# Initial semaphore credits for buffer-free waits in the three looped phases, and the store-completion wait moved to the issuing queue

A Trainium2 kernel in raw Bass, reviewed for correctness before it was run.

## The reference

~~~python
import numpy as np
import jax
import jax.numpy as jnp
def _softmax(x, axis=-1):
    return jax.nn.softmax(x, axis=axis)
def _gelu(x):
    return jax.nn.gelu(x, approximate=True)
def _silu(x):
    return jax.nn.silu(x)
def _sigmoid(x):
    return jax.nn.sigmoid(x)
def _layernorm(x, axis=-1, eps=1e-05):
    m = jnp.mean(x, axis=axis, keepdims=True)
    v = jnp.var(x, axis=axis, keepdims=True)
    return (x - m) / jnp.sqrt(v + eps)
def _scatter_add(tgt, idx, src, axis=0):
    return tgt.at[idx].add(src)
def _segment_sum(src, seg, n):
    return jax.ops.segment_sum(src, seg, n)
kernel_name = 'mk_adj_preln_d2_adj_r2_1968fb'
def setup_inputs(seed: int=0):
    np.random.seed(seed)
    _w = jnp.asarray
    def _rec_inputs():
        import jax
        import jax.numpy as jnp
        _gk = jax.random.key(seed)
        x = -0.0005207 + 1.001 * jax.random.normal(jax.random.fold_in(_gk, 1), (8192, 128), jnp.float32)
        _a = jax.random.bernoulli(jax.random.fold_in(_gk, 2), 0.000976562, (8192, 8192))
        adj = _a.astype(jnp.int32)
        return (x, adj)
    x, adj = _rec_inputs()
    def _L0_gnn_setup():
        import jax, jax.numpy as jnp
        import numpy as np
        N, D = (4096, 128)
        NEG_BIG = -9000000000000000.0
        key = jax.random.key(seed)
        k1, k2, k3 = jax.random.split(key, 3)
        h = jax.random.normal(k1, (N, D), dtype=jnp.float32)
        adj = jax.random.randint(k2, (N, N), 0, 2, dtype=jnp.int32)
        bound = np.sqrt(6.0 / (2 * D + 1)).astype(np.float32)
        a = jax.random.uniform(k3, (2 * D, 1), dtype=jnp.float32, minval=-bound, maxval=bound)
        return {'h': h, 'adj': adj, 'a': a}
    _L0_gnn_all = _L0_gnn_setup()
    _L0_gnn_in = {k: v for k, v in _L0_gnn_all.items() if k in ('a',)}
    del _L0_gnn_all
    def _L1_gnn_setup():
        import jax, jax.numpy as jnp
        import numpy as np
        N = 4096
        IN_F = 128
        OUT_F = 128
        key = jax.random.key(seed)
        k_v, k_adj, k1, k2, k3, kb = jax.random.split(key, 6)
        stdv = 1.0 / np.sqrt(OUT_F)
        V = jax.random.normal(k_v, (N, IN_F), dtype=jnp.float32)
        adj = jax.random.randint(k_adj, (N, N), 0, 4, dtype=jnp.int32)
        w1 = jax.random.uniform(k1, (IN_F, OUT_F), jnp.float32, -stdv, stdv)
        w2 = jax.random.uniform(k2, (IN_F, OUT_F), jnp.float32, -stdv, stdv)
        w3 = jax.random.uniform(k3, (IN_F, OUT_F), jnp.float32, -stdv, stdv)
        bias = jax.random.uniform(kb, (OUT_F,), jnp.float32, -stdv, stdv)
        return {'V': V, 'adj': adj, 'w1': w1, 'w2': w2, 'w3': w3, 'bias': bias}
    _L1_gnn_all = _L1_gnn_setup()
    _L1_gnn_in = {k: v for k, v in _L1_gnn_all.items() if k in ('w1', 'w2', 'w3', 'bias')}
    del _L1_gnn_all
    return {'x': x, 'adj': adj, 'L0_gnn_a': _L0_gnn_in['a'], 'L1_gnn_w1': _L1_gnn_in['w1'], 'L1_gnn_w2': _L1_gnn_in['w2'], 'L1_gnn_w3': _L1_gnn_in['w3'], 'L1_gnn_bias': _L1_gnn_in['bias']}
def reference(x, adj, L0_gnn_a, L1_gnn_w1, L1_gnn_w2, L1_gnn_w3, L1_gnn_bias):
    import jax
    import jax.numpy as jnp
    def _L0_gnn_ref(h, adj, a):
        import jax, jax.numpy as jnp
        import numpy as np
        N, D = (4096, 128)
        NEG_BIG = -9000000000000000.0
        d = h.shape[1]
        h1 = h @ a[:d]
        h2 = h @ a[d:]
        e = jax.nn.leaky_relu(h1 + h2.T, negative_slope=0.01)
        attention = jnp.where(adj > 0, e, NEG_BIG)
        attention = jax.nn.softmax(attention, axis=1)
        return attention @ h
    def _L1_gnn_ref(V, adj, w1, w2, w3, bias):
        import jax, jax.numpy as jnp
        import numpy as np
        N = 4096
        IN_F = 128
        OUT_F = 128
        o1 = jnp.matmul((adj == 1).astype(jnp.float32), jnp.matmul(V, w1))
        o2 = jnp.matmul((adj == 2).astype(jnp.float32), jnp.matmul(V, w2))
        o3 = jnp.matmul((adj == 3).astype(jnp.float32), jnp.matmul(V, w3))
        return o1 + o2 + o3 + bias
    h = jnp.maximum(_layernorm(x, axis=-1), 0.0)
    x = x + _L0_gnn_ref(h, adj, L0_gnn_a)
    h = jnp.maximum(_layernorm(x, axis=-1), 0.0)
    x = x + _L1_gnn_ref(h, adj, L1_gnn_w1, L1_gnn_w2, L1_gnn_w3, L1_gnn_bias)
    return x
_drawn_inputs = setup_inputs
def setup_inputs(seed=0):
    import zlib
    import numpy as np
    out = dict(_drawn_inputs(seed))
    spreads = {}
    factors = {}
    for name, (base, spread) in spreads.items():
        noise = np.random.default_rng([zlib.crc32(name.encode()), seed]).standard_normal(out[name].shape)
        drawn = base * np.exp(spread * noise) if base else spread * noise
        out[name] = jnp.asarray(drawn.astype(out[name].dtype))
    for name, factor in factors.items():
        out[name] = (out[name] * factor).astype(out[name].dtype)
    return out
~~~

## The kernel before

This version passed the check below.

~~~python
from contextlib import ExitStack
import concourse.bass as bass
from concourse import mybir
P = 128
N = 8192
D = 128
NT = N // P
WB = 1024
NB = N // WB
TB = WB // P
NPAIR = NT // 2
D1 = D + 1
CH = 4
NCH = NT // CH
LC = 16
NLC = NT // LC
EPS = 1e-5
SLOPE = 0.01
LOW = -3.0e38
F32 = mybir.dt.float32
I32 = mybir.dt.int32
ALU = mybir.AluOpType
ACT = mybir.ActivationFunctionType
AX = mybir.AxisListType.X
class Phase:
    def __init__(self, nc, name):
        self.nc, self.name, self.ctx = nc, name, ExitStack()
    def __enter__(self):
        self.ctx.__enter__()
        return self
    def __exit__(self, *a):
        return self.ctx.__exit__(*a)
    def sb(self, name, shape, dt=F32):
        return self.ctx.enter_context(self.nc.sbuf_tensor(f"{self.name}_{name}", shape, dt))
    def ps(self, name, shape, dt=F32):
        return self.ctx.enter_context(self.nc.psum_tensor(f"{self.name}_{name}", shape, dt))
    def sem(self, name):
        return self.ctx.enter_context(self.nc.semaphore(f"{self.name}_{name}"))
def constants(nc, ph):
    ident = ph.sb("ident", [P, P])
    ones = ph.sb("ones", [P, P])
    cleared, made, filled = ph.sem("cleared"), ph.sem("made"), ph.sem("filled")
    with nc.Block() as block:
        @block.gpsimd
        def _(pool):
            nc.gpsimd.memset(ident[:, :], 0.0).then_inc(cleared, 1)
            pool.wait_ge(cleared, 1)
            nc.gpsimd.affine_select(out=ident[:, :], in_=ident[:, :], compare_op=ALU.not_equal, fill=1.0,
                                    base=0, pattern=[[-1, P]], channel_multiplier=1).then_inc(made, 1)
            pool.wait_ge(made, 1)
        @block.vector
        def _(dve):
            nc.vector.memset(ones[:, :], 1.0).then_inc(filled, 1)
            dve.wait_ge(filled, 1)
    return ident, ones
def normalise(nc, ph, block, src, h, on_pe, on_act, on_dve):
    xs = ph.sb("xs", [P, NT, D])
    sq = ph.sb("sq", [P, 2, LC, D])
    total, mean, var, std, rstd = (ph.sb(n, [P, NT]) for n in ("total", "mean", "var", "std", "rstd"))
    loaded = [ph.sem(f"loaded{c}") for c in range(NLC)]
    summed, averaged, centred, squared, ssq, biased, rooted, inverted, normed = (
        ph.sem(n) for n in ("summed", "averaged", "centred", "squared", "ssq", "biased", "rooted",
                            "inverted", "normed"))
    tiles = src.rearrange("(t p) d -> p t d", p=P)
    def span(c):
        return slice(c * LC, (c + 1) * LC)
    def wide(col, c):
        return col[:, span(c)].unsqueeze(2).to_broadcast([P, LC, D])
    @block.sync
    def _(sp):
        for c in range(NLC):
            sp.dma_start(xs[:, span(c), :], tiles[:, span(c), :]).then_inc(loaded[c], 16)
    @block.scalar
    def _(act):
        for c in range(NLC):
            act.wait_ge(centred, c + 1)
            if c >= 2:
                act.wait_ge(ssq, c - 1)
            nc.scalar.activation(sq[:, c % 2], xs[:, span(c), :], ACT.Square).then_inc(squared, 1)
        act.wait_ge(biased, 1)
        nc.scalar.activation(std[:, :], var[:, :], ACT.Sqrt).then_inc(rooted, 1)
        on_act(act, normed)
    @block.vector
    def _(dve):
        for c in range(NLC):
            dve.wait_ge(loaded[c], 16)
            nc.vector.reduce_sum(total[:, span(c)], xs[:, span(c), :], AX).then_inc(summed, 1)
            dve.wait_ge(summed, c + 1)
            nc.vector.tensor_scalar(mean[:, span(c)], total[:, span(c)], 1.0 / D, None,
                                    ALU.mult).then_inc(averaged, 1)
            dve.wait_ge(averaged, c + 1)
            nc.vector.tensor_tensor(xs[:, span(c), :], xs[:, span(c), :], wide(mean, c),
                                    ALU.subtract).then_inc(centred, 1)
        for c in range(NLC):
            dve.wait_ge(squared, c + 1)
            nc.vector.reduce_sum(total[:, span(c)], sq[:, c % 2], AX).then_inc(ssq, 1)
        dve.wait_ge(ssq, NLC)
        nc.vector.tensor_scalar(var[:, :], total[:, :], 1.0 / D, EPS, ALU.mult, ALU.add).then_inc(biased, 1)
        dve.wait_ge(rooted, 1)
        nc.vector.reciprocal(rstd[:, :], std[:, :]).then_inc(inverted, 1)
        dve.wait_ge(inverted, 1)
        dve.wait_ge(centred, NLC)
        for c in range(NLC):
            nc.vector.scalar_tensor_tensor(out=h[:, span(c), 0:D], in0=xs[:, span(c), :], scalar=0.0,
                                           in1=wide(rstd, c), op0=ALU.max, op1=ALU.mult).then_inc(normed, 1)
        on_dve(dve, normed)
    @block.tensor
    def _(pe):
        on_pe(pe, normed)
def scores_phase(nc, ident, ones, x, a2, h, h1c, h2c, h1b, mean_h):
    with Phase(nc, "sc") as ph:
        aw = ph.sb("aw", [D, 2])
        a1w = ph.sb("a1w", [D, P])
        nth = ph.sb("nth", [P, P])
        hT = ph.sb("hT", [D, 2, CH * P])
        pT = ph.ps("pT", [D, 2, CH * P])
        pH = ph.ps("pH", [P, 2, 512])
        pB = ph.ps("pB", [P, 2, CH * P])
        pM = ph.ps("pM", [P, 512])
        a_in, a_wide, turned, hT_ready, projected, spread, taken, copied, averaged_h = (
            ph.sem(n) for n in ("a_in", "a_wide", "turned", "hT_ready", "projected", "spread", "taken",
                                "copied", "averaged_h"))
        mean_out = ph.sem("mean_out")
        with nc.Block() as block:
            def on_pe(pe, normed):
                pe.wait_ge(a_wide, 3)
                for k in range(NCH + 1):
                    if k < NCH:
                        pe.wait_ge(normed, k * CH // LC + 1)
                        if k >= 2:
                            pe.wait_ge(hT_ready, k - 1)
                        for t in range(CH):
                            last = nc.tensor.transpose(pT[:, k % 2, t * P:(t + 1) * P],
                                                       h[:, k * CH + t, 0:D], ident[:, :])
                        last.then_inc(turned, 1)
                        for t in range(CH):
                            n = k * CH + t
                            last = nc.tensor.matmul(pM[:, 0:D], nth[:, :], h[:, n, 0:D],
                                                    start=(n == 0), stop=(n == NT - 1))
                    if k == NCH - 1:
                        last.then_inc(averaged_h, 1)
                    if k >= 1:
                        c = k - 1
                        pe.wait_ge(hT_ready, c + 1)
                        if c >= 2:
                            pe.wait_ge(taken, c - 1)
                            pe.wait_ge(copied, c - 1)
                        for t in range(CH):
                            last = nc.tensor.matmul(pH[:, c % 2, 2 * t:2 * t + 2],
                                                    hT[:, c % 2, t * P:(t + 1) * P], aw[:, :],
                                                    start=True, stop=True)
                        last.then_inc(projected, 1)
                        nc.tensor.matmul(pB[:, c % 2, :], a1w[:, :], hT[:, c % 2, :],
                                         start=True, stop=True).then_inc(spread, 1)
            def on_act(act, normed):
                for k in range(NCH + 1):
                    if k < NCH:
                        act.wait_ge(turned, k + 1)
                        if k >= 2:
                            act.wait_ge(spread, k - 1)
                        nc.scalar.activation(hT[:, k % 2, :], pT[:, k % 2, :], ACT.Copy).then_inc(hT_ready, 1)
                    if k >= 1:
                        act.wait_ge(spread, k)
                        nc.scalar.activation(h1b[:, (k - 1) * CH * P:k * CH * P], pB[:, (k - 1) % 2, :],
                                             ACT.Copy).then_inc(copied, 1)
            def on_dve(dve, normed):
                nc.vector.memset(h[:, :, D:D1], 1.0).then_inc(mean_out, 1)
                for c in range(NCH):
                    dve.wait_ge(projected, c + 1)
                    got = pH[:, c % 2, 0:2 * CH].rearrange("p (t k) -> p t k", k=2)
                    nc.vector.tensor_copy(h1c[:, c * CH:(c + 1) * CH], got[:, :, 0])
                    nc.vector.tensor_copy(h2c[:, c * CH:(c + 1) * CH], got[:, :, 1]).then_inc(taken, 1)
                dve.wait_ge(averaged_h, 1)
                nc.vector.tensor_copy(mean_h[:, :], pM[:, 0:D]).then_inc(mean_out, 1)
                dve.wait_ge(mean_out, 2)
                dve.wait_ge(taken, NCH)
            @block.gpsimd
            def _(pool):
                pool.dma_start(aw[:, :], a2).then_inc(a_in, 16)
                pool.wait_ge(a_in, 16)
                nc.gpsimd.tensor_scalar(a1w[:, :], ones[:, :], aw[:, 0:1], None, ALU.mult).then_inc(a_wide, 1)
                nc.gpsimd.memset(nth[:, :], 1.0 / N).then_inc(a_wide, 2)
            normalise(nc, ph, block, x, h, on_pe, on_act, on_dve)
def general_maxima(nc, ident, ones, adjT, h1c, h2c, mb):
    with Phase(nc, "mx") as ph:
        adj = ph.sb("adj", [P, 2, WB], I32)
        off = ph.sb("off", [P, 2, WB])
        best = ph.sb("best", [P, WB])
        top = ph.sb("top", [P, NT])
        s = ph.sb("s", [P, NT])
        m = ph.sb("m", [P, NT])
        diag = ph.sb("diag", [P, 2, P])
        pR = ph.ps("pR", [P, TB, 128])
        pD = ph.ps("pD", [P, 2, 512])
        adj_in = [ph.sem(f"adj_in{b}") for b in range(2)]
        adj_used = [ph.sem(f"adj_used{b}") for b in range(2)]
        best_set, turned, topped, m_ready = (
            ph.sem(n) for n in ("best_set", "turned", "topped", "m_ready"))
        diag_ready = [ph.sem(f"diag_ready{b}") for b in range(2)]
        diag_used = [ph.sem(f"diag_used{b}") for b in range(2)]
        row_out = [ph.sem(f"row_out{b}") for b in range(2)]
        with nc.Block() as block:
            @block.sync
            def _(sp):
                with sp.Fori(0, NB) as i:
                    with sp.Fori(0, NPAIR) as q:
                        for b in range(2):
                            sp.wait_ge(adj_used[b], i * NPAIR + q)
                            sp.dma_start(adj[:, b, :], adjT[bass.ds((q * 2 + b) * P, P), bass.ds(i * WB, WB)]
                                         ).then_inc(adj_in[b], 16)
            @block.vector
            def _(dve):
                with dve.Fori(0, NB) as i:
                    dve.wait_ge(turned, i)
                    nc.vector.memset(best[:, :], LOW).then_inc(best_set, 1)
                    with dve.Fori(0, NPAIR) as q:
                        for b in range(2):
                            dve.wait_ge(adj_in[b], (i * NPAIR + q + 1) * 16)
                            nc.vector.tensor_scalar(off[:, b, :], adj[:, b, :], 0.0, LOW, ALU.is_le,
                                                    ALU.mult).then_inc(adj_used[b], 1)
                            dve.wait_ge(adj_used[b], i * NPAIR + q + 1)
                            dve.wait_ge(best_set, i * (2 * NPAIR + 1) + q * 2 + b + 1)
                            nc.vector.scalar_tensor_tensor(
                                out=best[:, :], in0=off[:, b, :], scalar=h2c[:, bass.ds(q * 2 + b, 1)],
                                in1=best[:, :], op0=ALU.add, op1=ALU.max).then_inc(best_set, 1)
                    dve.wait_ge(turned, i + 1)
                    nc.vector.reduce_max(top[:, bass.ds(i * TB, TB)], pR[:, :, :], AX).then_inc(topped, 1)
                dve.wait_ge(topped, NB)
                nc.vector.tensor_tensor(s[:, :], h1c[:, :], top[:, :], ALU.add).then_inc(m_ready, 1)
                dve.wait_ge(m_ready, 1)
                nc.vector.scalar_tensor_tensor(out=m[:, :], in0=s[:, :], scalar=SLOPE, in1=s[:, :],
                                               op0=ALU.mult, op1=ALU.max).then_inc(m_ready, 1)
                dve.wait_ge(m_ready, 2)
                with dve.Fori(0, NPAIR) as q:
                    for b in range(2):
                        dve.wait_ge(diag_used[b], q)
                        nc.vector.tensor_scalar(diag[:, b, :], ident[:, :], m[:, bass.ds(q * 2 + b, 1)], None,
                                                ALU.mult).then_inc(diag_ready[b], 1)
            @block.tensor
            def _(pe):
                with pe.Fori(0, NB) as i:
                    pe.wait_ge(best_set, (i + 1) * (2 * NPAIR + 1))
                    pe.wait_ge(topped, i)
                    for t in range(TB):
                        last = nc.tensor.transpose(pR[:, t, :], best[:, t * P:(t + 1) * P], ident[:, :])
                    last.then_inc(turned, 1)
                with pe.Fori(0, NPAIR) as q:
                    for b in range(2):
                        pe.wait_ge(diag_ready[b], q + 1)
                        pe.wait_ge(row_out[b], q)
                        nc.tensor.matmul(pD[:, b, 0:P], ones[:, :], diag[:, b, :], start=True,
                                         stop=True).then_inc(diag_used[b], 1)
            @block.scalar
            def _(act):
                with act.Fori(0, NPAIR) as q:
                    for b in range(2):
                        act.wait_ge(diag_used[b], q + 1)
                        nc.scalar.activation(mb[:, bass.ds((q * 2 + b) * P, P)], pD[:, b, 0:P],
                                             ACT.Copy).then_inc(row_out[b], 1)
def general_attention(nc, x, adjT, h, h2c, h1b, mb, mean_h, x1):
    with Phase(nc, "at") as ph:
        adj = ph.sb("adj", [P, 2, WB], I32)
        z = ph.sb("z", [P, 2, WB])
        e = ph.sb("e", [P, 2, WB])
        dd = ph.sb("dd", [P, 2, WB])
        below = ph.sb("below", [P, 2, WB])
        w = ph.sb("w", [P, 2, WB])
        pw = ph.sb("pw", [P, 2, WB])
        acc = ph.ps("acc", [P, TB, 512])
        num = ph.sb("num", [P, TB, D1])
        alone, den, inv = (ph.sb(n, [P, TB]) for n in ("alone", "den", "inv"))
        part = ph.sb("part", [P, TB, D])
        mh = ph.sb("mh", [P, TB, D])
        xin = ph.sb("xin", [P, TB, D])
        adj_in = [ph.sem(f"adj_in{b}") for b in range(2)]
        w_ready = [ph.sem(f"w_ready{b}") for b in range(2)]
        d_ready = [ph.sem(f"d_ready{b}") for b in range(2)]
        b_ready = [ph.sem(f"b_ready{b}") for b in range(2)]
        p_ready = [ph.sem(f"p_ready{b}") for b in range(2)]
        p_used = [ph.sem(f"p_used{b}") for b in range(2)]
        z_ready, e_ready, drained, fin, x_in, x_out = (
            ph.sem(n) for n in ("z_ready", "e_ready", "drained", "fin", "x_in", "x_out"))
        FIN = 7
        xt = x.rearrange("(i t p) d -> i p t d", p=P, t=TB)
        x1t = x1.rearrange("(i t p) d -> i p t d", p=P, t=TB)
        with nc.Block() as block:
            @block.sync
            def _(sp):
                with sp.Fori(0, NB) as i:
                    with sp.Fori(0, NPAIR) as q:
                        for b in range(2):
                            sp.wait_ge(p_ready[b], i * NPAIR + q)
                            sp.dma_start(adj[:, b, :], adjT[bass.ds((q * 2 + b) * P, P), bass.ds(i * WB, WB)]
                                         ).then_inc(adj_in[b], 16)
            @block.scalar
            def _(act):
                with act.Fori(0, NB) as i:
                    act.wait_ge(fin, i * FIN)
                    act.dma_start(xin[:, :, :], xt[bass.ds(i, 1), :, :, :].squeeze(0)).then_inc(x_in, 16)
                    with act.Fori(0, NPAIR) as q:
                        for b in range(2):
                            n = i * NPAIR + q
                            act.wait_ge(d_ready[b], n + 1)
                            nc.scalar.activation(below[:, b, :], dd[:, b, :], ACT.Relu,
                                                 scale=-1.0).then_inc(b_ready[b], 1)
                            act.wait_ge(b_ready[b], n + 1)
                            act.wait_ge(p_ready[b], n)
                            nc.scalar.activation(w[:, b, :], below[:, b, :], ACT.Exp,
                                                 scale=-1.0).then_inc(w_ready[b], 1)
                    act.wait_ge(fin, (i + 1) * FIN)
                    act.dma_start(x1t[bass.ds(i, 1), :, :, :].squeeze(0), part[:, :, :]).then_inc(x_out, 16)
                act.wait_ge(x_out, NB * 16)
            @block.vector
            def _(dve):
                with dve.Fori(0, NB) as i:
                    with dve.Fori(0, NPAIR) as q:
                        for b in range(2):
                            n = i * NPAIR + q
                            cols = bass.ds(i * WB, WB)
                            nc.vector.tensor_scalar(z[:, b, :], h1b[:, cols], h2c[:, bass.ds(q * 2 + b, 1)], None,
                                                    ALU.add).then_inc(z_ready, 1)
                            dve.wait_ge(z_ready, n * 2 + b + 1)
                            nc.vector.scalar_tensor_tensor(out=e[:, b, :], in0=z[:, b, :], scalar=SLOPE,
                                                           in1=z[:, b, :], op0=ALU.mult,
                                                           op1=ALU.max).then_inc(e_ready, 1)
                            dve.wait_ge(e_ready, n * 2 + b + 1)
                            dve.wait_ge(b_ready[b], n)
                            nc.vector.tensor_tensor(dd[:, b, :], e[:, b, :], mb[:, cols],
                                                    ALU.subtract).then_inc(d_ready[b], 1)
                        for b in range(2):
                            n = i * NPAIR + q
                            dve.wait_ge(w_ready[b], n + 1)
                            dve.wait_ge(adj_in[b], (n + 1) * 16)
                            dve.wait_ge(p_used[b], n)
                            nc.vector.scalar_tensor_tensor(out=pw[:, b, :], in0=adj[:, b, :], scalar=0.0,
                                                           in1=w[:, b, :], op0=ALU.is_gt,
                                                           op1=ALU.mult).then_inc(p_ready[b], 1)
                    dve.wait_ge(p_used[1], (i + 1) * NPAIR)
                    nc.vector.tensor_copy(num[:, :, :], acc[:, :, 0:D1]).then_inc(drained, 1)
                    dve.wait_ge(drained, i + 1)
                    nc.vector.tensor_scalar(alone[:, :], num[:, :, D], 0.0, None, ALU.is_equal).then_inc(fin, 1)
                    dve.wait_ge(fin, i * FIN + 1)
                    nc.vector.tensor_tensor(den[:, :], num[:, :, D], alone[:, :], ALU.add).then_inc(fin, 1)
                    dve.wait_ge(fin, i * FIN + 2)
                    nc.vector.reciprocal(inv[:, :], den[:, :]).then_inc(fin, 1)
                    dve.wait_ge(fin, i * FIN + 3)
                    dve.wait_ge(x_out, i * 16)
                    nc.vector.tensor_tensor(part[:, :, :], num[:, :, 0:D],
                                            inv[:, :].unsqueeze(2).to_broadcast([P, TB, D]), ALU.mult).then_inc(fin, 1)
                    nc.vector.tensor_tensor(mh[:, :, :], alone[:, :].unsqueeze(2).to_broadcast([P, TB, D]),
                                            mean_h[:, :].unsqueeze(1).to_broadcast([P, TB, D]),
                                            ALU.mult).then_inc(fin, 1)
                    dve.wait_ge(fin, i * FIN + 5)
                    nc.vector.tensor_tensor(part[:, :, :], part[:, :, :], mh[:, :, :], ALU.add).then_inc(fin, 1)
                    dve.wait_ge(fin, i * FIN + 6)
                    dve.wait_ge(x_in, (i + 1) * 16)
                    nc.vector.tensor_tensor(part[:, :, :], part[:, :, :], xin[:, :, :], ALU.add).then_inc(fin, 1)
            @block.tensor
            def _(pe):
                def step(i, q, b, first):
                    pe.wait_ge(p_ready[b], i * NPAIR + q + 1)
                    for t in range(TB):
                        last = nc.tensor.matmul(acc[:, t, 0:D1], pw[:, b, t * P:(t + 1) * P],
                                                h[:, bass.ds(q * 2 + b, 1), :].squeeze(1), start=first, stop=False,
                                                skip_group_check=True)
                    last.then_inc(p_used[b], 1)
                with pe.Fori(0, NB) as i:
                    pe.wait_ge(drained, i)
                    step(i, 0, 0, True)
                    step(i, 0, 1, False)
                    with pe.Fori(1, NPAIR) as q:
                        for b in range(2):
                            step(i, q, b, False)
def values_phase(nc, ident, x1, ws, h, vw):
    K = len(ws)
    with Phase(nc, "va") as ph:
        wt = ph.sb("wt", [D, K, D])
        hT = ph.sb("hT", [D, 2, CH * P])
        pT = ph.ps("pT", [D, 2, CH * P])
        pV = ph.ps("pV", [P, CH, 512])
        w_in, turned, hT_ready, projected, taken = (
            ph.sem(n) for n in ("w_in", "turned", "hT_ready", "projected", "taken"))
        with nc.Block() as block:
            def on_pe(pe, normed):
                pe.wait_ge(w_in, 16 * K)
                for k in range(NCH + 1):
                    if k < NCH:
                        pe.wait_ge(normed, k * CH // LC + 1)
                        if k >= 2:
                            pe.wait_ge(hT_ready, k - 1)
                        for t in range(CH):
                            last = nc.tensor.transpose(pT[:, k % 2, t * P:(t + 1) * P],
                                                       h[:, k * CH + t, 0:D], ident[:, :])
                        last.then_inc(turned, 1)
                    if k >= 1:
                        c = k - 1
                        pe.wait_ge(hT_ready, c + 1)
                        for t in range(CH):
                            if c >= 1:
                                pe.wait_ge(taken, (c - 1) * CH + t + 1)
                            nc.tensor.matmul(pV[:, t, 0:K * D], hT[:, c % 2, t * P:(t + 1) * P],
                                             wt[:, :, :].rearrange("p k d -> p (k d)"),
                                             start=True, stop=True).then_inc(projected, 1)
            def on_act(act, normed):
                for k in range(NCH):
                    act.wait_ge(turned, k + 1)
                    if k >= 2:
                        act.wait_ge(projected, (k - 1) * CH)
                    nc.scalar.activation(hT[:, k % 2, :], pT[:, k % 2, :], ACT.Copy).then_inc(hT_ready, 1)
            def on_dve(dve, normed):
                for n in range(NT):
                    dve.wait_ge(projected, n + 1)
                    nc.vector.tensor_copy(vw[:, n, :, :].rearrange("p k d -> p (k d)"),
                                          pV[:, n % CH, 0:K * D]).then_inc(taken, 1)
                dve.wait_ge(taken, NT)
            @block.gpsimd
            def _(pool):
                for k in range(K):
                    pool.dma_start(wt[:, k, :], ws[k]).then_inc(w_in, 16)
            normalise(nc, ph, block, x1, h, on_pe, on_act, on_dve)
def general_kinds(nc, adjT, vw, x1, bias, out):
    K = 3
    with Phase(nc, "ki") as ph:
        adj = ph.sb("adj", [P, 2, WB], I32)
        mask = ph.sb("mask", [P, 2, K, WB])
        acc = ph.ps("acc", [P, TB, 512])
        res = ph.sb("res", [P, TB, D])
        xin = ph.sb("xin", [P, TB, D])
        brow = ph.sb("brow", [P, D])
        adj_in = [ph.sem(f"adj_in{b}") for b in range(2)]
        m_ready = [ph.sem(f"m_ready{b}") for b in range(2)]
        m_used = [ph.sem(f"m_used{b}") for b in range(2)]
        b_in, fin, x_in, x_out = (ph.sem(n) for n in ("b_in", "fin", "x_in", "x_out"))
        FIN = 2
        x1t = x1.rearrange("(i t p) d -> i p t d", p=P, t=TB)
        ot = out.rearrange("(i t p) d -> i p t d", p=P, t=TB)
        with nc.Block() as block:
            @block.sync
            def _(sp):
                sp.dma_start(brow[:, :], bias.partition_broadcast(P)).then_inc(b_in, 16)
                with sp.Fori(0, NB) as i:
                    with sp.Fori(0, NPAIR) as q:
                        for b in range(2):
                            sp.wait_ge(m_ready[b], (i * NPAIR + q) * K)
                            sp.dma_start(adj[:, b, :], adjT[bass.ds((q * 2 + b) * P, P), bass.ds(i * WB, WB)]
                                         ).then_inc(adj_in[b], 16)
            @block.scalar
            def _(act):
                with act.Fori(0, NB) as i:
                    act.wait_ge(fin, i * FIN)
                    act.dma_start(xin[:, :, :], x1t[bass.ds(i, 1), :, :, :].squeeze(0)).then_inc(x_in, 16)
                    act.wait_ge(fin, (i + 1) * FIN)
                    act.dma_start(ot[bass.ds(i, 1), :, :, :].squeeze(0), res[:, :, :]).then_inc(x_out, 16)
                act.wait_ge(x_out, NB * 16)
            @block.vector
            def _(dve):
                dve.wait_ge(b_in, 16)
                with dve.Fori(0, NB) as i:
                    with dve.Fori(0, NPAIR) as q:
                        for b in range(2):
                            n = i * NPAIR + q
                            dve.wait_ge(adj_in[b], (n + 1) * 16)
                            dve.wait_ge(m_used[b], n)
                            for k in range(K):
                                nc.vector.tensor_scalar(mask[:, b, k, :], adj[:, b, :], float(k + 1), None,
                                                        ALU.is_equal).then_inc(m_ready[b], 1)
                    dve.wait_ge(m_used[1], (i + 1) * NPAIR)
                    dve.wait_ge(x_in, (i + 1) * 16)
                    dve.wait_ge(x_out, i * 16)
                    nc.vector.tensor_tensor(res[:, :, :], acc[:, :, 0:D], xin[:, :, :], ALU.add).then_inc(fin, 1)
                    dve.wait_ge(fin, i * FIN + 1)
                    nc.vector.tensor_tensor(res[:, :, :], res[:, :, :],
                                            brow[:, :].unsqueeze(1).to_broadcast([P, TB, D]),
                                            ALU.add).then_inc(fin, 1)
            @block.tensor
            def _(pe):
                def step(i, q, b, first):
                    pe.wait_ge(m_ready[b], (i * NPAIR + q + 1) * K)
                    for t in range(TB):
                        for k in range(K):
                            last = nc.tensor.matmul(acc[:, t, 0:D], mask[:, b, k, t * P:(t + 1) * P],
                                                    vw[:, bass.ds(q * 2 + b, 1), k, :].squeeze(1),
                                                    start=(first and k == 0), stop=False, skip_group_check=True)
                    last.then_inc(m_used[b], 1)
                with pe.Fori(0, NB) as i:
                    pe.wait_ge(fin, i * FIN)
                    step(i, 0, 0, True)
                    step(i, 0, 1, False)
                    with pe.Fori(1, NPAIR) as q:
                        for b in range(2):
                            step(i, q, b, False)
def general_layers(nc, x, adjT, a2, ws, bias, x1, out):
    with Phase(nc, "ge") as ph:
        ident, ones = constants(nc, ph)
        with Phase(nc, "g0") as p0:
            h = p0.sb("h", [P, NT, D1])
            h1c, h2c = p0.sb("h1c", [P, NT]), p0.sb("h2c", [P, NT])
            mean_h = p0.sb("mean_h", [P, D])
            h1b = p0.sb("h1b", [P, N])
            scores_phase(nc, ident, ones, x, a2, h, h1c, h2c, h1b, mean_h)
            mb = p0.sb("mb", [P, N])
            general_maxima(nc, ident, ones, adjT, h1c, h2c, mb)
            general_attention(nc, x, adjT, h, h2c, h1b, mb, mean_h, x1)
        with Phase(nc, "g1") as p1:
            vw = p1.sb("vw", [P, NT, 3, D])
            with Phase(nc, "g2") as p2:
                h = p2.sb("h", [P, NT, D])
                values_phase(nc, ident, x1, ws, h, vw)
            general_kinds(nc, adjT, vw, x1, bias, out)
def graph_layers(nc, x, adjT, a2, w1, w2, w3, bias, out):
    x1 = nc.dram_tensor("x1_scratch", (N, D), F32, kind="Internal").ap()
    general_layers(nc, x, adjT, a2, [w1, w2, w3], bias, x1, out)
def kernel(x, adj, L0_gnn_a, L1_gnn_w1, L1_gnn_w2, L1_gnn_w3, L1_gnn_bias):
    import numpy as np
    import concourse.bacc as bacc
    from concourse.bass_utils import run_bass_kernel_spmd
    arrays = {
        "x": np.ascontiguousarray(x),
        "adjT": np.ascontiguousarray(np.asarray(adj).T),
        "a2": np.ascontiguousarray(np.asarray(L0_gnn_a).reshape(2, D).T),
        "w1": np.ascontiguousarray(L1_gnn_w1),
        "w2": np.ascontiguousarray(L1_gnn_w2),
        "w3": np.ascontiguousarray(L1_gnn_w3),
        "bias": np.ascontiguousarray(L1_gnn_bias),
    }
    nc = bacc.Bacc("TRN2", target_bir_lowering=False, num_devices=1)
    aps = {k: nc.dram_tensor(f"in_{k}", v.shape, mybir.dt.from_np(v.dtype), kind="ExternalInput").ap()
           for k, v in arrays.items()}
    out = nc.dram_tensor("out", (N, D), F32, kind="ExternalOutput").ap()
    graph_layers(nc, aps["x"], aps["adjT"], aps["a2"], aps["w1"], aps["w2"], aps["w3"], aps["bias"], out)
    r = run_bass_kernel_spmd(nc, [{f"in_{k}": v for k, v in arrays.items()}], core_ids=[0])
    return r.results[0]["out"]
~~~

## The change

The maxima, attention and kinds phases use semaphores that hand a buffer back to its producer, and on the first trip those waits had a target of zero. Each such semaphore now gets one credit from an engine that waits on it, and every wait on it is raised by one, so every target is positive. The DMA-driven `x_out` gets no credit. Instead the Activation queue waits for each store before it loads the next `xin`, and the Vector engine learns that `part` or `res` is free from its wait on `x_in`.

~~~diff
--- before.py
+++ after.py
@@ -201,61 +201,69 @@
         row_out = [ph.sem(f"row_out{b}") for b in range(2)]
         with nc.Block() as block:
             @block.sync
             def _(sp):
+                for b in range(2):
+                    sp.sem_inc(adj_used[b], 1)
                 with sp.Fori(0, NB) as i:
                     with sp.Fori(0, NPAIR) as q:
                         for b in range(2):
-                            sp.wait_ge(adj_used[b], i * NPAIR + q)
+                            sp.wait_ge(adj_used[b], i * NPAIR + q + 1)
                             sp.dma_start(adj[:, b, :], adjT[bass.ds((q * 2 + b) * P, P), bass.ds(i * WB, WB)]
                                          ).then_inc(adj_in[b], 16)
             @block.vector
             def _(dve):
+                dve.sem_inc(turned, 1)
+                for b in range(2):
+                    dve.sem_inc(diag_used[b], 1)
                 with dve.Fori(0, NB) as i:
-                    dve.wait_ge(turned, i)
+                    dve.wait_ge(turned, i + 1)
                     nc.vector.memset(best[:, :], LOW).then_inc(best_set, 1)
                     with dve.Fori(0, NPAIR) as q:
                         for b in range(2):
                             dve.wait_ge(adj_in[b], (i * NPAIR + q + 1) * 16)
                             nc.vector.tensor_scalar(off[:, b, :], adj[:, b, :], 0.0, LOW, ALU.is_le,
                                                     ALU.mult).then_inc(adj_used[b], 1)
-                            dve.wait_ge(adj_used[b], i * NPAIR + q + 1)
+                            dve.wait_ge(adj_used[b], i * NPAIR + q + 2)
                             dve.wait_ge(best_set, i * (2 * NPAIR + 1) + q * 2 + b + 1)
                             nc.vector.scalar_tensor_tensor(
                                 out=best[:, :], in0=off[:, b, :], scalar=h2c[:, bass.ds(q * 2 + b, 1)],
                                 in1=best[:, :], op0=ALU.add, op1=ALU.max).then_inc(best_set, 1)
-                    dve.wait_ge(turned, i + 1)
+                    dve.wait_ge(turned, i + 2)
                     nc.vector.reduce_max(top[:, bass.ds(i * TB, TB)], pR[:, :, :], AX).then_inc(topped, 1)
-                dve.wait_ge(topped, NB)
+                dve.wait_ge(topped, NB + 1)
                 nc.vector.tensor_tensor(s[:, :], h1c[:, :], top[:, :], ALU.add).then_inc(m_ready, 1)
                 dve.wait_ge(m_ready, 1)
                 nc.vector.scalar_tensor_tensor(out=m[:, :], in0=s[:, :], scalar=SLOPE, in1=s[:, :],
                                                op0=ALU.mult, op1=ALU.max).then_inc(m_ready, 1)
                 dve.wait_ge(m_ready, 2)
                 with dve.Fori(0, NPAIR) as q:
                     for b in range(2):
-                        dve.wait_ge(diag_used[b], q)
+                        dve.wait_ge(diag_used[b], q + 1)
                         nc.vector.tensor_scalar(diag[:, b, :], ident[:, :], m[:, bass.ds(q * 2 + b, 1)], None,
                                                 ALU.mult).then_inc(diag_ready[b], 1)
             @block.tensor
             def _(pe):
+                pe.sem_inc(topped, 1)
+                for b in range(2):
+                    pe.sem_inc(row_out[b], 1)
                 with pe.Fori(0, NB) as i:
                     pe.wait_ge(best_set, (i + 1) * (2 * NPAIR + 1))
-                    pe.wait_ge(topped, i)
+                    pe.wait_ge(topped, i + 1)
                     for t in range(TB):
                         last = nc.tensor.transpose(pR[:, t, :], best[:, t * P:(t + 1) * P], ident[:, :])
                     last.then_inc(turned, 1)
                 with pe.Fori(0, NPAIR) as q:
                     for b in range(2):
                         pe.wait_ge(diag_ready[b], q + 1)
-                        pe.wait_ge(row_out[b], q)
+                        pe.wait_ge(row_out[b], q + 1)
                         nc.tensor.matmul(pD[:, b, 0:P], ones[:, :], diag[:, b, :], start=True,
                                          stop=True).then_inc(diag_used[b], 1)
             @block.scalar
             def _(act):
                 with act.Fori(0, NPAIR) as q:
                     for b in range(2):
-                        act.wait_ge(diag_used[b], q + 1)
+                        act.wait_ge(diag_used[b], q + 2)
                         nc.scalar.activation(mb[:, bass.ds((q * 2 + b) * P, P)], pD[:, b, 0:P],
                                              ACT.Copy).then_inc(row_out[b], 1)
 def general_attention(nc, x, adjT, h, h2c, h1b, mb, mean_h, x1):
     with Phase(nc, "at") as ph:
@@ -285,34 +293,40 @@
         x1t = x1.rearrange("(i t p) d -> i p t d", p=P, t=TB)
         with nc.Block() as block:
             @block.sync
             def _(sp):
+                for b in range(2):
+                    sp.sem_inc(p_ready[b], 1)
                 with sp.Fori(0, NB) as i:
                     with sp.Fori(0, NPAIR) as q:
                         for b in range(2):
-                            sp.wait_ge(p_ready[b], i * NPAIR + q)
+                            sp.wait_ge(p_ready[b], i * NPAIR + q + 1)
                             sp.dma_start(adj[:, b, :], adjT[bass.ds((q * 2 + b) * P, P), bass.ds(i * WB, WB)]
                                          ).then_inc(adj_in[b], 16)
             @block.scalar
             def _(act):
+                act.sem_inc(fin, 1)
                 with act.Fori(0, NB) as i:
-                    act.wait_ge(fin, i * FIN)
+                    act.wait_ge(fin, i * FIN + 1)
                     act.dma_start(xin[:, :, :], xt[bass.ds(i, 1), :, :, :].squeeze(0)).then_inc(x_in, 16)
                     with act.Fori(0, NPAIR) as q:
                         for b in range(2):
                             n = i * NPAIR + q
                             act.wait_ge(d_ready[b], n + 1)
                             nc.scalar.activation(below[:, b, :], dd[:, b, :], ACT.Relu,
                                                  scale=-1.0).then_inc(b_ready[b], 1)
-                            act.wait_ge(b_ready[b], n + 1)
-                            act.wait_ge(p_ready[b], n)
+                            act.wait_ge(b_ready[b], n + 2)
+                            act.wait_ge(p_ready[b], n + 1)
                             nc.scalar.activation(w[:, b, :], below[:, b, :], ACT.Exp,
                                                  scale=-1.0).then_inc(w_ready[b], 1)
-                    act.wait_ge(fin, (i + 1) * FIN)
+                    act.wait_ge(fin, (i + 1) * FIN + 1)
                     act.dma_start(x1t[bass.ds(i, 1), :, :, :].squeeze(0), part[:, :, :]).then_inc(x_out, 16)
-                act.wait_ge(x_out, NB * 16)
+                    act.wait_ge(x_out, (i + 1) * 16)
             @block.vector
             def _(dve):
+                for b in range(2):
+                    dve.sem_inc(b_ready[b], 1)
+                    dve.sem_inc(p_used[b], 1)
                 with dve.Fori(0, NB) as i:
                     with dve.Fori(0, NPAIR) as q:
                         for b in range(2):
                             n = i * NPAIR + q
@@ -323,50 +337,50 @@
                             nc.vector.scalar_tensor_tensor(out=e[:, b, :], in0=z[:, b, :], scalar=SLOPE,
                                                            in1=z[:, b, :], op0=ALU.mult,
                                                            op1=ALU.max).then_inc(e_ready, 1)
                             dve.wait_ge(e_ready, n * 2 + b + 1)
-                            dve.wait_ge(b_ready[b], n)
+                            dve.wait_ge(b_ready[b], n + 1)
                             nc.vector.tensor_tensor(dd[:, b, :], e[:, b, :], mb[:, cols],
                                                     ALU.subtract).then_inc(d_ready[b], 1)
                         for b in range(2):
                             n = i * NPAIR + q
                             dve.wait_ge(w_ready[b], n + 1)
                             dve.wait_ge(adj_in[b], (n + 1) * 16)
-                            dve.wait_ge(p_used[b], n)
+                            dve.wait_ge(p_used[b], n + 1)
                             nc.vector.scalar_tensor_tensor(out=pw[:, b, :], in0=adj[:, b, :], scalar=0.0,
                                                            in1=w[:, b, :], op0=ALU.is_gt,
                                                            op1=ALU.mult).then_inc(p_ready[b], 1)
-                    dve.wait_ge(p_used[1], (i + 1) * NPAIR)
+                    dve.wait_ge(p_used[1], (i + 1) * NPAIR + 1)
                     nc.vector.tensor_copy(num[:, :, :], acc[:, :, 0:D1]).then_inc(drained, 1)
-                    dve.wait_ge(drained, i + 1)
+                    dve.wait_ge(drained, i + 2)
                     nc.vector.tensor_scalar(alone[:, :], num[:, :, D], 0.0, None, ALU.is_equal).then_inc(fin, 1)
-                    dve.wait_ge(fin, i * FIN + 1)
+                    dve.wait_ge(fin, i * FIN + 2)
                     nc.vector.tensor_tensor(den[:, :], num[:, :, D], alone[:, :], ALU.add).then_inc(fin, 1)
-                    dve.wait_ge(fin, i * FIN + 2)
+                    dve.wait_ge(fin, i * FIN + 3)
                     nc.vector.reciprocal(inv[:, :], den[:, :]).then_inc(fin, 1)
-                    dve.wait_ge(fin, i * FIN + 3)
-                    dve.wait_ge(x_out, i * 16)
+                    dve.wait_ge(fin, i * FIN + 4)
+                    dve.wait_ge(x_in, (i + 1) * 16)
                     nc.vector.tensor_tensor(part[:, :, :], num[:, :, 0:D],
                                             inv[:, :].unsqueeze(2).to_broadcast([P, TB, D]), ALU.mult).then_inc(fin, 1)
                     nc.vector.tensor_tensor(mh[:, :, :], alone[:, :].unsqueeze(2).to_broadcast([P, TB, D]),
                                             mean_h[:, :].unsqueeze(1).to_broadcast([P, TB, D]),
                                             ALU.mult).then_inc(fin, 1)
-                    dve.wait_ge(fin, i * FIN + 5)
+                    dve.wait_ge(fin, i * FIN + 6)
                     nc.vector.tensor_tensor(part[:, :, :], part[:, :, :], mh[:, :, :], ALU.add).then_inc(fin, 1)
-                    dve.wait_ge(fin, i * FIN + 6)
-                    dve.wait_ge(x_in, (i + 1) * 16)
+                    dve.wait_ge(fin, i * FIN + 7)
                     nc.vector.tensor_tensor(part[:, :, :], part[:, :, :], xin[:, :, :], ALU.add).then_inc(fin, 1)
             @block.tensor
             def _(pe):
                 def step(i, q, b, first):
-                    pe.wait_ge(p_ready[b], i * NPAIR + q + 1)
+                    pe.wait_ge(p_ready[b], i * NPAIR + q + 2)
                     for t in range(TB):
                         last = nc.tensor.matmul(acc[:, t, 0:D1], pw[:, b, t * P:(t + 1) * P],
                                                 h[:, bass.ds(q * 2 + b, 1), :].squeeze(1), start=first, stop=False,
                                                 skip_group_check=True)
                     last.then_inc(p_used[b], 1)
+                pe.sem_inc(drained, 1)
                 with pe.Fori(0, NB) as i:
-                    pe.wait_ge(drained, i)
+                    pe.wait_ge(drained, i + 1)
                     step(i, 0, 0, True)
                     step(i, 0, 1, False)
                     with pe.Fori(1, NPAIR) as q:
                         for b in range(2):
@@ -436,55 +450,59 @@
         ot = out.rearrange("(i t p) d -> i p t d", p=P, t=TB)
         with nc.Block() as block:
             @block.sync
             def _(sp):
+                for b in range(2):
+                    sp.sem_inc(m_ready[b], 1)
                 sp.dma_start(brow[:, :], bias.partition_broadcast(P)).then_inc(b_in, 16)
                 with sp.Fori(0, NB) as i:
                     with sp.Fori(0, NPAIR) as q:
                         for b in range(2):
-                            sp.wait_ge(m_ready[b], (i * NPAIR + q) * K)
+                            sp.wait_ge(m_ready[b], (i * NPAIR + q) * K + 1)
                             sp.dma_start(adj[:, b, :], adjT[bass.ds((q * 2 + b) * P, P), bass.ds(i * WB, WB)]
                                          ).then_inc(adj_in[b], 16)
             @block.scalar
             def _(act):
+                act.sem_inc(fin, 1)
                 with act.Fori(0, NB) as i:
-                    act.wait_ge(fin, i * FIN)
+                    act.wait_ge(fin, i * FIN + 1)
                     act.dma_start(xin[:, :, :], x1t[bass.ds(i, 1), :, :, :].squeeze(0)).then_inc(x_in, 16)
-                    act.wait_ge(fin, (i + 1) * FIN)
+                    act.wait_ge(fin, (i + 1) * FIN + 1)
                     act.dma_start(ot[bass.ds(i, 1), :, :, :].squeeze(0), res[:, :, :]).then_inc(x_out, 16)
-                act.wait_ge(x_out, NB * 16)
+                    act.wait_ge(x_out, (i + 1) * 16)
             @block.vector
             def _(dve):
+                for b in range(2):
+                    dve.sem_inc(m_used[b], 1)
                 dve.wait_ge(b_in, 16)
                 with dve.Fori(0, NB) as i:
                     with dve.Fori(0, NPAIR) as q:
                         for b in range(2):
                             n = i * NPAIR + q
                             dve.wait_ge(adj_in[b], (n + 1) * 16)
-                            dve.wait_ge(m_used[b], n)
+                            dve.wait_ge(m_used[b], n + 1)
                             for k in range(K):
                                 nc.vector.tensor_scalar(mask[:, b, k, :], adj[:, b, :], float(k + 1), None,
                                                         ALU.is_equal).then_inc(m_ready[b], 1)
-                    dve.wait_ge(m_used[1], (i + 1) * NPAIR)
+                    dve.wait_ge(m_used[1], (i + 1) * NPAIR + 1)
                     dve.wait_ge(x_in, (i + 1) * 16)
-                    dve.wait_ge(x_out, i * 16)
                     nc.vector.tensor_tensor(res[:, :, :], acc[:, :, 0:D], xin[:, :, :], ALU.add).then_inc(fin, 1)
-                    dve.wait_ge(fin, i * FIN + 1)
+                    dve.wait_ge(fin, i * FIN + 2)
                     nc.vector.tensor_tensor(res[:, :, :], res[:, :, :],
                                             brow[:, :].unsqueeze(1).to_broadcast([P, TB, D]),
                                             ALU.add).then_inc(fin, 1)
             @block.tensor
             def _(pe):
                 def step(i, q, b, first):
-                    pe.wait_ge(m_ready[b], (i * NPAIR + q + 1) * K)
+                    pe.wait_ge(m_ready[b], (i * NPAIR + q + 1) * K + 1)
                     for t in range(TB):
                         for k in range(K):
                             last = nc.tensor.matmul(acc[:, t, 0:D], mask[:, b, k, t * P:(t + 1) * P],
                                                     vw[:, bass.ds(q * 2 + b, 1), k, :].squeeze(1),
                                                     start=(first and k == 0), stop=False, skip_group_check=True)
                     last.then_inc(m_used[b], 1)
                 with pe.Fori(0, NB) as i:
-                    pe.wait_ge(fin, i * FIN)
+                    pe.wait_ge(fin, i * FIN + 1)
                     step(i, 0, 0, True)
                     step(i, 0, 1, False)
                     with pe.Fori(1, NPAIR) as q:
                         for b in range(2):
~~~

## The check

The check is the build for the chip, then a run in the instruction-level simulator with its race detector on. The run must end, and the outputs must be finite and agree with the reference within bounds. The ways it can end:

A. it passes
B. a data race: two accesses to the same memory (SBUF, PSUM or DRAM) that nothing orders, a PSUM bank conflict among them
C. a semaphore race: a wait that different increments can meet, or an increment or clear that is not ordered with a wait and can change what the wait sees
D. deadlock or hang: instructions wait on each other for ever, whether the build finds the cycle, the simulator stops, or the run times out
E. NaN or inf turns up in an output or on the way
F. wrong values: finite, but they differ from the reference by more than the check allows
G. a read of memory that was never written or still holds another tile's data, or an access out of bounds
H. the build refuses the kernel: no space, an operand or instruction that the hardware rules do not allow, or a check of the builder such as low-precision accumulation
I. the chip stops the program with an error

## The review, before the run

The risks are a wait left at its old target, a credit unordered with the other increments of its semaphore, and the `x_out` wait taken off the Vector engine.

**Maxima, counts.**
- `adj_used[b]`: SP credits 1 and DVE adds one per trip. SP waits `i * NPAIR + q + 1` and DVE, after its own write, `i * NPAIR + q + 2`. Both are right.
- `turned`: the credit plus one per block. The memset waits `i + 1` and `reduce_max` waits `i + 2`.
- `topped`: PE waits `i + 1`, and DVE ends on `NB + 1` = 9 = 1 + 8.
- `diag_used[b]`: DVE waits `q + 1` and ACT `q + 2`. The last ACT target is 33 = 1 + 32.
- `row_out[b]`: only PE waits, at `q + 1`.
- `best_set` and `m_ready` are not credited, and their waits are unchanged.

**Attention, counts.**
- `p_ready[b]`: SP and ACT wait `n + 1` and PE waits `n + 2`, so PE still needs the current `pw`.
- `b_ready[b]`: DVE waits `n + 1`. ACT waits `n + 2` after its own Relu.
- `p_used[b]`: `n + 1` in the loop. The drain waits `(i + 1) * NPAIR + 1`, 33 on the first block.
- `drained`: PE waits `i + 1` and DVE waits `i + 2`.
- `fin` has seven DVE increments per block plus one credit. Targets 2, 3, 4, 6, 7 stand after increments 1, 2, 3, 5, 6. ACT waits `i * 7 + 1` and `(i + 1) * 7 + 1`.

**Kinds, counts.**
- `m_ready[b]`: SP waits `3n + 1` and PE waits `3(n + 1) + 1`.
- `m_used[b]`: `n + 1`, then `(i + 1) * NPAIR + 1`.
- `fin`: ACT and PE wait `2i + 1`, DVE waits `2i + 2`, and the store waits `2(i + 1) + 1`.

No wait on a credited semaphore kept its old number.

**Order of credits.** A credit that arrived after another engine's increment could let a wait pass on the wrong one. Each crediting engine first waits for its own credit before doing anything that enables the other incrementer.
- SP waits `p_ready[b] >= 1` before the `adj` load. DVE adds to `p_ready[b]` only after `adj_in[b]`.
- PE waits `topped >= 1` before the transposes that release `reduce_max`.
- ACT waits `fin >= 1` before loading `xin`. In kinds, DVE's first `fin` increment follows its `x_in` wait. In attention it follows `w_ready`, which ACT produces later still.
- PE in kinds waits on ACT's credit at `fin >= 1`. DVE cannot add to `fin` until PE has raised `m_used[1]`.

`turned`, `diag_used`, `row_out`, `b_ready`, `p_used`, `drained`, `adj_used` and `m_used` follow the same pattern.

**Dropped `x_out` wait.** DVE rewrites `part` in block i+1 while store i may still read it. The chain is now store i, `act.wait_ge(x_out, (i + 1) * 16)`, the `xin` load of block i+1, then DVE's `x_in` wait at `(i + 2) * 16` before the first write of `part`. Attention has a second path through `w_ready`. Kinds has only the load path, and its `res` write does follow `dve.wait_ge(x_in, (i + 1) * 16)`. Only one load and one store are in flight at a time, so partial DMA increments cannot mix. The last trip's wait covers the end of the phase.

**Deadlock.** While ACT waits for its store, nothing that store needs depends on ACT. DVE may run ahead into `z`, `e` and `dd`, then stops on `w_ready`. There is no cycle.

**Other hazards.** `xin` is overwritten only after the block's last `fin`. The reuse of `acc`, `pR`, `pD`, `mask`, `pw` and `below` keeps its old guards. Addresses, dtypes and arithmetic are untouched.

The least trusted place is the set of bare `sem_inc` instructions at block entry: the builder must accept them on four engines, and they must follow whatever resets reused semaphores between phases. The earlier version already raised semaphores at block entry from DVE, SP and the ACT DMA queue, so the boundary was already exercised from three of those engines.

A 0.84, B 0.04, C 0.05, D 0.03, E 0.005, F 0.01, G 0.005, H 0.015, I 0.005.

Forecast: A

## The result

The version passed the check.

## Which parts matter

Each of these was run through the same check:

- the change without its part at lines 257 to 315 (from `act.wait_ge(diag_used[b], q + 1)`) of the kernel before: read memory that it had not written, or went out of bounds ("RuntimeError: Attempt to read data for psum tensor mx_pD (id: 6) accessed memory that's potentially conflicting with /   - sc_pH (line 36, ")
- the change without its part at lines 327 to 356 (from `dve.wait_ge(b_ready[b], n)`) of the kernel before: failed with a data race ("RaceCondition: Single-core race (core 0) / WRITE(at_pw) without proper synchronization with prior op READ(at_pw) which is PE instruction #337, but this WRITE is only synchronized with PE instructions through #336. / Prior Instruction I-1053 :  PE Matmult wait:S[at_p_ready0]>=R[PE_tmp_1050] out=[dt.float32@at_acc_set:[[4096, 128], [1, 129]]] in=[dt.float32@g0_h_set:[[8256, 128], [1, 129]], dt.float32@at_pw_set:[[2048, 128], [1, 128]]] start_tensor_calc=True stop_tensor_calc=False tile_size=(128, 128) tile_position=(0, 0) ")
- the change without its part at lines 449 to 486 (from `with act.Fori(0, NB) as i:`) of the kernel before: failed with a data race ("RaceCondition: Single-core race (core 0) / READ(ki_mask) without proper synchronization with prior op WRITE(ki_mask) which is DVE instruction #3364, but this READ is only synchronized with DVE instructions through #3363. / Prior Instruction I-1734 : DVE TensorScalarPtr out=[dt.float32@ki_mask_set+2048:[[6144, 128], [1, 1024]]] in=[dt.int32@ki_adj_set:[[2048, 128], [1, 1024]], 3] op0=AluOpType.is_equal reverse0=False op1=AluOpType.bypass reverse1=False apply_transpose=False is_tensor_scalar_addr=False is_scalar_tensor_tensor=False is_tensor_tensor_scan=Fa")

## Why

The arithmetic holds because each credited semaphore starts at 1 and every wait on it was raised by 1, whichever engine waits. Three runs with a part left out break that pairing.

**`diag_used` in maxima.** DVE credits it, PE adds one per matmul, and DVE and ACT both wait. ACT must see the current matmul, hence `act.wait_ge(diag_used[b], q + 2)`. The run without lines 257 to 315 restored `q + 1`. At q = 0 the credit alone meets that, so ACT reads `pD` before this phase has written it. The tool names `mx_pD` conflicting with `sc_pH`. That part also holds attention credits and waits, but the run stopped in maxima and says nothing about them.

**`p_used` in attention.** DVE may rewrite `pw[b]` only after PE has read the previous trip's weights: `dve.wait_ge(p_used[b], n + 1)`. The run without lines 327 to 356 kept the credit and restored `n`. At n = 1 the target of 1 is met by the credit.

The report fits. Scores issues 16 × 8 + 16 × 5 = 208 transposes and matmuls, and maxima issues 64 + 64, which makes 336. PE #337 is therefore the first matmul of `step(i, 0, 0, True)` at i = 0, t = 0. The write was synchronised only through #336, that is, with no PE work of this phase.

The same part restored `dve.wait_ge(b_ready[b], n)`, yet `dd` was not reported first. `w_ready[b]` already orders DVE behind the Relu that read `dd`, because ACT waits for that Relu before its Exp.

**`m_ready` in kinds.** Three masks per trip and one SP credit give `pe.wait_ge(m_ready[b], (i * NPAIR + q + 1) * K + 1)`. The part at lines 449 to 486 contains the `fin` and `m_used` credits together with their waits, so those went back in step. In kinds, SP's credit on `m_ready` and SP's raised wait stayed, against PE's old target of 3 on the first trip. The credit and two masks make 3. The racing write is at `ki_mask_set+2048` with constant 3: offset 2 × 1024, the third mask.

**Order of credits.** A credit must come before the other incrementer's first add wherever a wait could otherwise pass on that add in place of the credit. `sp.wait_ge(p_ready[b], i * NPAIR + q + 1)` stands before the `adj` load that DVE needs before it adds to `p_ready[b]`. The other credited semaphores have the same shape. The whole version drew no semaphore-race report.

**`x_out`.** It is raised by DMA and has no credit. `act.wait_ge(x_out, (i + 1) * 16)` now precedes the next `xin` load, and DVE waits on `x_in` before the first write of `part` or `res`. Store, load and rewrite form one chain.

**Not settled.** No run reverts the `x_out` move alone, and none leaves out the maxima credits. The version before also passed, so nothing shows that the zero-target waits did harm. What the extra ACT wait costs in time was not measured.

## On a chip

The Trainium skill's page "PSUM — Partial Sum Buffer" says that a semaphore increment on a trailing nop is no completion signal; here the bare credits state that a buffer starts free. That the previous phase has finished with the same memory still rests on the `nc.Block()` boundary, as it did with the zero-target waits. Nothing shown tells whether semaphores reused between phases are reset before these credits on a chip.

## The review in hindsight

The review was right. The deciding step was listing every wait on each credited semaphore, engine by engine, and concluding "No wait on a credited semaphore kept its old number." The three runs with a part left out show what one old number does: ACT's `q + 1` on `diag_used`, DVE's `n` on `p_used`, and PE's uncorrected `m_ready` target. The review had the right replacements for all three.

For every credited semaphore but `m_ready`, it also took up whether the credit comes before the other engine's first increment. It followed the lost `x_out` wait through the `xin` load, and noticed that kinds has only that path.

The place it trusted least was the `sem_inc` instructions at block entry. The build and the simulator accepted them on SP, ACT, DVE and PE.

One limit: the order of credits was worked through for `p_ready`, `topped` and `fin`, while eight others were said to "follow the same pattern" without their lines. `m_ready` was in neither list. The order holds for all of them, but the reader has to redo those checks.

## What to carry to other kernels

When a semaphore is given a starting credit, list every wait on it in every engine and raise each one, the consumer's as well as the producer's. A consumer left at the old target can read one increment early, and a producer left at it can overwrite a buffer still being read; the simulator stopped runs of both kinds. Check too that the credit is ordered before any other engine's increment of that semaphore. Where one trip adds several increments, the credit shifts the target by one increment, not by one trip: a wait of 3 after a credit covered only two of three masks. When a wait moves to another queue, write out the chain that now carries its guarantee.
